# A change to a kernel

A Trainium2 kernel in raw Bass for eight cores. Each change is traced through the code before it is run; then its result is given, and at the end why.

## The inputs

From the reference program:

~~~python
kernel_name = 'mk_seq_postln_d1_jaxref_1024_4cdcf6'
def setup_inputs(seed: int = 0):
    np.random.seed(seed)
    _w = jnp.asarray
    def _L0_attn_setup():
        import jax, jax.numpy as jnp
        import numpy as np
        D_MODEL = 1024
        N_HEADS = 16
        def get_freqs(seq, n_dim):
            inv = 1.0 / 10000.0 ** (jnp.arange(0, n_dim, 2, dtype=jnp.float32) / n_dim)
            pos = jnp.arange(seq, dtype=jnp.float32)
            return pos[:, None] * inv[None, :]
        def rope(x, freq):
            xf = x.astype(jnp.float32)
            x1 = xf[..., 0::2]
            x2 = xf[..., 1::2]
            cos = jnp.cos(freq)[None, :, None, :]
            sin = jnp.sin(freq)[None, :, None, :]
            r1 = x1 * cos - x2 * sin
            r2 = x1 * sin + x2 * cos
            out = jnp.stack([r1, r2], axis=-1).reshape(x.shape)
            return out.astype(x.dtype)
        key = jax.random.key(seed)
        k1, k2, k3, k4, k5 = jax.random.split(key, 5)
        batch, seq = (2, 2048)
        x = jax.random.normal(k1, (batch, seq, D_MODEL), dtype=jnp.float16)
        scale = jnp.float16(0.02)
        qw = jax.random.normal(k2, (D_MODEL, D_MODEL), dtype=jnp.float16) * scale
        kw = jax.random.normal(k3, (D_MODEL, D_MODEL), dtype=jnp.float16) * scale
        vw = jax.random.normal(k4, (D_MODEL, D_MODEL), dtype=jnp.float16) * scale
        ow = jax.random.normal(k5, (D_MODEL, D_MODEL), dtype=jnp.float16) * scale
        return {'x': x, 'qw': qw, 'kw': kw, 'vw': vw, 'ow': ow}
    _L0_attn_in = _L0_attn_setup()
    def _L0_ffn_setup():
        import jax, jax.numpy as jnp
        import numpy as np
        H = 1024
        I = 4096
        E = 4
        LN_EPS = 1e-12
        def _layer_norm(x, gamma, beta, eps=LN_EPS):
            mu = jnp.mean(x, axis=-1, keepdims=True)
            var = jnp.mean(jnp.square(x - mu), axis=-1, keepdims=True)
            return (x - mu) * jax.lax.rsqrt(var + eps) * gamma + beta
        key = jax.random.key(seed)
        ks = jax.random.split(key, 8)
        B, S = (4, 512)
        scale = 0.02
        return {'hidden_states': jax.random.normal(ks[0], (B, S, H), jnp.float32), 'W_router': jax.random.normal(ks[1], (H, E), jnp.float32) * scale, 'W1': jax.random.normal(ks[2], (E, H, I), jnp.float32) * scale, 'b1': jax.random.normal(ks[3], (E, I), jnp.float32) * scale, 'Wo': jax.random.normal(ks[4], (I, H), jnp.float32) * scale, 'bo': jax.random.normal(ks[5], (H,), jnp.float32) * scale, 'ln_gamma': jnp.ones((H,), jnp.float32), 'ln_beta': jnp.zeros((H,), jnp.float32)}
    _L0_ffn_in = _L0_ffn_setup()
    _d = {
        "L0_attn_x": _L0_attn_in["x"],
        "L0_attn_qw": _L0_attn_in["qw"],
        "L0_attn_kw": _L0_attn_in["kw"],
        "L0_attn_vw": _L0_attn_in["vw"],
        "L0_attn_ow": _L0_attn_in["ow"],
        "L0_ffn_W_router": _L0_ffn_in["W_router"],
        "L0_ffn_W1": _L0_ffn_in["W1"],
        "L0_ffn_b1": _L0_ffn_in["b1"],
        "L0_ffn_Wo": _L0_ffn_in["Wo"],
        "L0_ffn_bo": _L0_ffn_in["bo"],
        "L0_ffn_ln_gamma": _L0_ffn_in["ln_gamma"],
        "L0_ffn_ln_beta": _L0_ffn_in["ln_beta"],
    }
    _x0 = _d["L0_attn_x"]
    _d["L0_attn_x"] = jax.random.normal(jax.random.fold_in(jax.random.key(seed), 1), (16, 2048, 1024), dtype=_x0.dtype)
    del _x0
    return _d
~~~

## The kernel

This version passes the check below. Parts that the changes do not touch are left out, as marked.

~~~python
import numpy as np
import concourse.bass as bass
import concourse.mybir as mybir
from concourse.bass_utils import run_bass_kernel_spmd
F32 = mybir.dt.float32
F16 = mybir.dt.float16
I32 = mybir.dt.int32
U8 = mybir.dt.uint8
AF = mybir.ActivationFunctionType
ALU = mybir.AluOpType
AX = mybir.AxisListType
D = 1024
S = 2048
# ... lines 14 to 16 left out
NH = 16
NCH = 8
TG = 512
NTG = S // TG
NP = NH // 2
NGR = NTG * NP
NE = 4
DFF = 4096
NIC = DFF // 128
SCALE = 1.0 / 32.0
# ... lines 27 to 30 left out
NSMALL = 3
NB = NBIG + NSMALL
# ... lines 33 to 39 stand in the diff
    def __init__(self, nc, base, lo, hi):
        self.nc, self.base, self.at, self.hi = nc, base, lo, hi
    def alloc(self, name, shape, dtype):
        per_part = int(np.prod(shape[1:])) * mybir.dt.size(dtype)
        h = self.nc.alloc_sbuf_tensor_at(name, list(shape), dtype, offset=self.base + self.at)
        self.at += (per_part + 31) // 32 * 32
        assert self.at <= self.hi, (name, self.at, self.hi)
        return h
def build():
    nc = bass.Bass("TRN2", target_bir_lowering=False)
    xT_d = nc.dram_tensor("xT", [D, T], F16, kind="ExternalInput").ap()
    xrows_d = nc.dram_tensor("xrows", [T, D], F16, kind="ExternalInput").ap()
    qw_d = nc.dram_tensor("qwq", [4, 128, NCH * 256], F16, kind="ExternalInput").ap()
    kw_d = nc.dram_tensor("kwq", [4, 128, NCH * 256], F16, kind="ExternalInput").ap()
    vw_d = nc.dram_tensor("vwh", [2, 128, NCH * 512], F16, kind="ExternalInput").ap()
    ow_d = nc.dram_tensor("oww", [D, D], F16, kind="ExternalInput").ap()
    wrb_d = nc.dram_tensor("wrb", [128, NE * D], F32, kind="ExternalInput").ap()
    w1_d = nc.dram_tensor("w1r", [NIC, 4, 128, 1024], F32, kind="ExternalInput").ap()
    b1_d = nc.dram_tensor("b1c", [128, 128], F32, kind="ExternalInput").ap()
# ... lines 59 to 66 left out
    gd_d = nc.dram_tensor("gd", [NST, 128, NIC, 2, 128], F16, kind="Internal").ap()
# ... lines 68 to 75 left out
    att_d = nc.inline_tensor(att_np.astype(np.float16), "att_c")
    id32_d = nc.inline_tensor(np.eye(128, dtype=np.float32), "id32_c")
    pp = np.arange(128, dtype=np.float32)
    parts = [("first", np.array([4.0, 3.0, 2.0, 1.0])), ("c256", 256.0 * np.arange(1, 17)),
# ... lines 80 to 89 left out
    kc_d = nc.inline_tensor(np.ascontiguousarray(kc_np), "kc_c")
    tri_np = np.concatenate([np.triu(np.ones((128, 128)), 1), np.ones((128, 128))], axis=1)
    tri_d = nc.inline_tensor(tri_np.astype(np.float16), "tri_c")
    backing = nc.alloc_sbuf_tensor("backing", [128, CAP], U8)
    base = nc.lookup_mloc(backing).addr
    RP = Region(nc, base, 0, FREE0)
# ... lines 96 to 109 stand in the diff
    RA = Region(nc, base, FREE0, E0)
    qT_s = [RA.alloc(f"qT{p}", [128, S], F16) for p in range(NP)]
    kT_s = [RA.alloc(f"kT{p}", [128, S], F16) for p in range(NP)]
    vp_s = RA.alloc("vp", [128, 16 * 1040], F16)
    RX = Region(nc, base, E0, E1)
    xts_s = RX.alloc("xts", [128, NCH * S], F16)
    rt1_s = RX.alloc("rt1", [128, 2 * TG], F32)
    RX = Region(nc, base, E1, CAP)
    wqk_s = [[RX.alloc(f"w{n}{i}", [128, NCH * 256], F16) for n in "qk"] for i in range(2)]
    wv_s = RX.alloc("wv", [128, NCH * 512], F16)
    ccs_s = RX.alloc("ccs", [128, S], F32)
    sss_s = RX.alloc("sss", [128, S], F32)
# ... lines 122 to 130 stand in the diff
    sq16a_s = nc.alloc_sbuf_tensor_at("sq16a", [128, D], F16, offset=base + RE.at)
    t32_s = RE.alloc("t32", [128, TG], F32)
# ... lines 133 to 139 stand in the diff
    X0 = RF.at
    xh_s = RF.alloc("xh", [128, NCH * SLOTS], F16)
    XL0 = RF.at
    xl_s = RF.alloc("xl", [128, NCH * SLOTS], F16)
# ... lines 144 to 147 left out
    X1 = RF.at
    w1t_s = [[RF.alloc(f"w1t{i}_{k}", [128, NE * 128], F16) for k in range(16)]
# ... lines 150 to 152 left out
    G0 = RF.at
    gf_s = [RF.alloc(f"gf{i}", [128, 256], F32) for i in range(3)]
    gst_s = [RF.alloc(f"gst{i}", [128, 512], F16) for i in range(3)]
    b1b_s = RF.alloc("b1b", [128, NB * NIC], F32)
# ... lines 157 to 162 stand in the diff
    ge_s = RR.alloc("ge", [128, NT * NE], F32)
    mx_s = RR.alloc("mx", [128, NT], F32)
    oh_s = RR.alloc("oh", [128, NT * NE], F32)
    ohh_s = RR.alloc("ohh", [128, NT * NE], F16)
    tot_s = RR.alloc("tot", [128, NT * NE], F32)
    cum_s = RR.alloc("cum", [128, NT * NE], F32)
    rk_s = RR.alloc("rk", [128, NT * NE], F32)
    wk_s = RR.alloc("wk", [128, NT * NE], F32)
    sm_s = RR.alloc("sm", [128, 256], F32)
    cmp_s = RR.alloc("cmp", [128, 64], F32)
    be_s = RR.alloc("be", [128, NB * NE], F32)
    bw_s = RR.alloc("bw", [128, NB * NE], F32)
    slotf_s = RR.alloc("slotf", [128, NT], F32)
    sloti_s = RR.alloc("sloti", [128, 3 * NT], I32)
    hl_s = RR.alloc("hl", [128, 2 * NT], F32)
    ohl_s = RR.alloc("ohl", [128, NT * 128], F16)
    eq_s = RR.alloc("eq", [128, NT * NST], F32)
    rh_s = RR.alloc("rh", [128, NT * 2 * NST], F16)
    idf_s = RR.alloc("idf", [128, 4 * NST], F32)
    b1w_s = RR.alloc("b1w", [128, NB * NIC], F32)
# ... lines 183 to 185 left out
    woh_s = RW.alloc("woh", [128, NIC * D], F16)
    wol_s = RW.alloc("wol", [128, NIC * D], F16)
    y_s = [RW.alloc(f"y{i}", [128, D], F32) for i in range(2)]
    sq16_s = RW.alloc("sq16", [128, D], F16)
    gt_s = [nc.alloc_sbuf_tensor_at(f"gt{i}", [128, NIC * 256], F16,
                                    offset=base + X1 + i * 16384) for i in range(2)]
    gam_s, bet_s = [nc.alloc_sbuf_tensor_at(n, [128, D], F32,
                                            offset=base + X1 + 32768 + i * 4096)
                    for i, n in enumerate(("gams", "bets"))]
    bo_s = nc.alloc_sbuf_tensor_at("bos", [128, D], F32, offset=base + G0)
    PA = nc.alloc_psum_tensor("PA", [128, 2048], F32)
    PB = nc.alloc_psum_tensor("PB", [128, 1024], F32)
    PC = nc.alloc_psum_tensor("PC", [128, 1024], F32)
    def sem(name):
        return nc.alloc_semaphore(name=f"sem_{name}")
    d_const = sem("d_const")
# ... lines 202 to 207 left out
    d_rc = sem("d_rc")
# ... lines 209 to 218 left out
    mx_t, mx_v, negc_v, crow_t, crow_k = (sem("mx_t"), sem("mx_v"), sem("negc_v"), sem("crow_t"),
                                          sem("crow_k"))
    sc_t, exp_s, hi_s, hi_v, lo_p, lo_v, pv_t = (
        sem("sc_t"), sem("exp_s"), sem("hi_s"), sem("hi_v"), sem("lo_p"), sem("lo_v"), sem("pv_t"))
    raw_k, rc_v, mul_v, atl_v = sem("raw_k"), sem("rc_v"), sem("mul_v"), sem("atl_v")
    ow_t, z_v, ms_s, var_v, rt_s, x1_v = (sem("ow_t"), sem("z_v"), sem("ms_s"), sem("var_v"),
# ... lines 225 to 237 left out
    def group(s, g):
        return s * NGR + g
    def n_units(g):
        return 4 * (g // NP) + 4
    def unit0(s, g):
        qg, p = g // NP, g % NP
        return s * 320 + NP * 2 * qg * (qg + 1) + p * n_units(g)
    def unit_cols(g, kt):
        return max(0, kt - 4 * (g // NP)) * 128
    def on_act(n):
        return n % 4 != 3
    def acts(n):
# ... lines 250 to 265 stand in the diff
    def bin_tiles(b):
        return [2 * b, 2 * b + 1] if b < NBIG else [NBIG + b]
    def bin_cols(b):
# ... lines 269 to 275 stand in the diff
                        in_=xT_d[:, s * S:(s + 1) * S].rearrange("(d p) t -> p d t", p=128)
                        ).then_inc(d_xts, 16)
        def wqk_load(s, qd):
            if 4 * s + qd >= 2:
                E.wait_ge(proj_t, 32 * s + 8 * (qd - 1))
            for w, src in enumerate((qw_d, kw_d)):
                E.dma_start(out=wqk_s[qd % 2][w][:], in_=src[qd]).then_inc(d_wqk[qd % 2], 16)
        def rotated_out(s, qd, w):
            n = (s * 4 + qd) * 2 + w
            E.wait_ge(rope_v, 4 * (n + 1))
            for j in range(2):
                dst = (qT_s, kT_s)[w][2 * qd + j]
                for hh in range(2):
                    for eo in range(2):
                        r = 64 * j + 32 * hh
                        E.dma_start(out=dst[64 * hh + 32 * eo:64 * hh + 32 * eo + 32, :],
                                    in_=ro_s[w][r:r + 32, eo * S:(eo + 1) * S]
                                    ).then_inc(d_ro[w], 16)
        def sums_out(s, g):
            G = group(s, g)
            E.wait_ge(raw_k, G + 1)
# ... lines 297 to 303 left out
        def recips_back(s, g):
            G = group(s, g)
# ... lines 306 to 308 left out
            E.wait_ge(d_rs, 16 * (G + 1))
            if G:
# ... lines 311 to 318 stand in the diff
                E.dma_start(out=xrow_s[t % 2][:], in_=xrows_d[t * 128:(t + 1) * 128, :]
                            ).then_inc(d_xrow[t % 2], 16)
        for s in range(NSEQ):
            if s == 0:
                xts_load(0)
            else:
                E.wait_ge(pv_t, 320 * s)
                E.wait_ge(lo_v, 80 * s)
# ... lines 327 to 329 left out
                E.wait_ge(ow_t, 16 * s)
            wqk_load(s, 0)
            E.dma_start(out=wv_s[:], in_=vw_d[0]).then_inc(d_wv, 16)
            for dst, srcp in ((ccs_s, cc_d.ap()), (sss_s, ss_d.ap())):
                E.dma_start(out=dst[:], in_=srcp).then_inc(d_cs, 16)
# ... lines 335 to 349 left out
            E.dma_start(out=ow_s[:].rearrange("p (d t) -> p d t", d=NP),
                        in_=ow_d.rearrange("(d p) t -> p d t", p=128)).then_inc(d_ow, 16)
# ... lines 352 to 364 stand in the diff
                E.wait_ge(sll_v, 2 * (k - 1))
            E.dma_start(out=stage_s[k % 2][:], in_=w1_d[k // 4, k % 4]).then_inc(d_slab[k % 2], 16)
# ... lines 367 to 375 left out
        def g_load(st):
            b = st // 2 if st < 2 * NBIG else st - NBIG
            last = (NIC - 1) * NB + b
            for i in range(3):
                n = (last - i) // 3 + 1
# ... lines 381 to 383 left out
            elif st == 1:
# ... lines 385 to 391 left out
        for k in range(NIC):
# ... lines 393 to 399 left out
            elif k == 16:
                g_load(1)
        E.wait_ge(wol_k, NIC)
        for dst, srcp in ((gam_s, gam_d), (bet_s, bet_d)):
            E.dma_start(out=dst[:], in_=srcp).then_inc(d_tail, 16)
        for st in range(2, NST):
            g_load(st)
    def pool_prog(E):
        def lows(s, g, kt):
            n = unit0(s, g) + kt
            if on_act(n):
# ... lines 411 to 420 stand in the diff
            for g in range(NGR):
                for kt in range(n_units(g)):
                    lows(s, g, kt)
                if bursts(g) is not None:
                    for tt in range(4):
                        t = s * 16 + bursts(g) * 4 + tt
# ... lines 427 to 457 left out
        E.dma_start(out=bo_s[:], in_=bo_d).then_inc(d_bo, 16)
# ... lines 459 to 480 left out
                out_scatter(st - 1)
        out_scatter(NST - 1)
# ... lines 483 to 489 stand in the diff
            if w == 0 and tg == 0:
                E.wait_ge(d_wqk[qd % 2], 32 * (2 * s + qd // 2 + 1))
            if u >= 2:
                E.wait_ge(rope_rd, u - 1)
            for dc in range(NCH):
                rhs = xts_s[:, dc * S + tg * TG:dc * S + (tg + 1) * TG]
                for eo in range(2):
                    mm = E.matmul(ps[:, eo * 512:(eo + 1) * 512],
                                  wqk_s[qd % 2][w][:, dc * 256 + eo * 128:dc * 256 + eo * 128 + 128],
                                  rhs, start=(dc == 0), stop=(dc == NCH - 1))
            mm.then_inc(proj_t, 1)
        def v_task(s, half, tt):
            u = s * 32 + half * 16 + tt
            ps = PB[:, (u % 2) * 512:(u % 2) * 512 + 512]
            if tt == 0:
                E.wait_ge(d_wv, 16 * (2 * s + half + 1))
            if u >= 2:
                E.wait_ge(vev_s, u - 1)
            for dc in range(NCH):
                mm = E.matmul(ps, xts_s[:, dc * S + tt * 128:dc * S + (tt + 1) * 128],
                              wv_s[:, dc * 512:(dc + 1) * 512],
                              start=(dc == 0), stop=(dc == NCH - 1))
            mm.then_inc(vproj_t, 1)
        def max_task(s, g, k):
            G, qg, p = group(s, g), g // NP, g % NP
            j, ch = k // (qg + 1), k % (qg + 1)
            n = unit0(s, g) + k
            q0 = qg * 512 + j * 128
# ... lines 518 to 525 stand in the diff
                              kT_s[p][r, ch * 512:ch * 512 + w], start=True, stop=(ch < qg),
                              tile_position=(64 * h, 0))
            if ch == qg:
                for h in range(2):
                    mm = E.matmul(PC[:, h * 512 + 128 * j:h * 512 + 128 * j + 128], id64_s,
                                  mskq_s, start=False, stop=True)
            mm.then_inc(mx_t, 1)
# ... lines 533 to 541 stand in the diff
        def scores(s, g, kt):
            G, qg, p = group(s, g), g // NP, g % NP
            n = unit0(s, g) + kt
            c0 = unit_cols(g, kt)
            ps = PA[:, (n % 2) * 1024:(n % 2) * 1024 + 1024]
            if n >= 2:
                E.wait_ge(exp_s, n - 1)
# ... lines 549 to 555 stand in the diff
                         qT_s[p][r, qg * 512 + c0:qg * 512 + 512], start=True, stop=False,
# ... lines 557 to 563 stand in the diff
                    mm = E.matmul(ps[:, h * 512 + c0:h * 512 + c0 + 128], id64_s, mskt_s,
                                  start=False, stop=True)
            mm.then_inc(sc_t, 1)
        def values(s, g, kt):
            G, p = group(s, g), g % NP
            n = unit0(s, g) + kt
            c0 = unit_cols(g, kt)
            if kt == 0 and G:
                E.wait_ge(raw_k, G)
            for lo in range(2):
                if on_act(n):
# ... lines 575 to 581 stand in the diff
                                  src[:, h * 512 + c0:h * 512 + 512], start=(kt == 0 and lo == 0),
                                  stop=(kt == n_units(g) - 1 and lo == 1))
            mm.then_inc(pv_t, 1)
        def values_back(s, g, i, first):
            while i < LAG and g > first:
# ... lines 587 to 611 stand in the diff
                    for tg in range(NTG):
                        qk_task(s, qd, w, tg)
                        v_task(s, qd // 2, (qd % 2) * 8 + w * 4 + tg)
            E.wait_ge(vev_s, 32 * (s + 1))
# ... lines 616 to 640 stand in the diff
        E.matmul(PA[:, 0:128], tri_s[:, 0:128], ohh_s[:], start=True, stop=True)
        E.matmul(PA[:, 512:640], tri_s[:, 128:256], ohh_s[:], start=True,
                 stop=True).then_inc(rank_t, 1)
        E.wait_ge(rh_v, 1)
        for t in range(NT):
            mm = E.matmul(PB[:, 0:2 * NST], ohl_s[:, t * 128:(t + 1) * 128],
                          rh_s[:, t * 2 * NST:(t + 1) * 2 * NST],
                          start=(t == 0), stop=(t == NT - 1))
        mm.then_inc(id_t, 1)
        E.wait_ge(id_v, 1)
        def bin_transposes(b):
            for st in bin_tiles(b):
                PX = (PB, PC)[st % 2]
# ... lines 654 to 656 left out
                for c in range(NCH):
                    mm = E.transpose(PX[:, c * 128:(c + 1) * 128],
                                     rows_s[st % 2][:, c * 128:(c + 1) * 128], id32_s[:])
                mm.then_inc(tr_t, 1)
# ... lines 661 to 666 left out
        for ic in range(NIC):
# ... lines 668 to 670 left out
            for b in range(NB):
                G = ic * NB + b
                c0, n = bin_cols(b)
# ... lines 674 to 680 left out
                ps = PA[:, (G % 4) * 512:(G % 4) * 512 + n]
# ... lines 682 to 684 left out
                for dc in range(NCH):
                    wh = w1t_s[ip][2 * dc][:, bass.ds(off, 128)]
                    wl = w1t_s[ip][2 * dc + 1][:, bass.ds(off, 128)]
                    xh = xTh_s[dc][:, c0:c0 + n]
                    xl = xTl_s[dc][:, c0:c0 + n]
                    E.matmul(ps, wh, xh, start=(dc == 0), stop=False)
                    E.matmul(ps, wh, xl, start=False, stop=False)
                    mm = E.matmul(ps, wl, xh, start=False, stop=(dc == NCH - 1))
                mm.then_inc(ff_t, 1)
# ... lines 694 to 700 left out
        bank = (PA[:, 0:1024], PA[:, 1024:2048], PB[:, :], PC[:, :])
        for st in range(NST):
            ps, g = bank[st % 4], gt_s[st % 2]
            if st >= 4:
                E.wait_ge(tz_v, st - 3)
            for ic in range(NIC):
# ... lines 707 to 713 left out
                for j in (0, 512):
                    E.matmul(ps[:, j:j + 512], gh, woh_s[:, ic * D + j:ic * D + j + 512],
                             start=(ic == 0), stop=False)
                for j in (0, 512):
                    E.matmul(ps[:, j:j + 512], gh, wol_s[:, ic * D + j:ic * D + j + 512],
                             start=False, stop=False)
                for j in (0, 512):
                    mm = E.matmul(ps[:, j:j + 512], gl, woh_s[:, ic * D + j:ic * D + j + 512],
                                  start=False, stop=(ic == NIC - 1))
            mm.then_inc(y_t, 1)
    def scalar_prog(E):
        E.wait_ge(k_eps, 1)
        def exps(s, g, kt):
            n = unit0(s, g) + kt
# ... lines 728 to 743 stand in the diff
            E.wait_ge(pv_t, unit0(s, g) + n_units(g))
            if G >= 3:
                E.wait_ge(mul_v, G - 2)
            E.activation(raw_s[G % 3][:], PB[0:65, :], AF.Copy).then_inc(raw_k, 1)
# ... lines 748 to 754 stand in the diff
            for half in range(2):
                for tt in range(16):
                    u = s * 32 + half * 16 + tt
                    E.wait_ge(vproj_t, u + 1)
                    E.activation(
                        vp_s[:, tt * 1040 + half * 520:tt * 1040 + half * 520 + 520]
                        .rearrange("p (h c) -> p h c", c=65)[:, :, 0:64],
                        PB[:, (u % 2) * 512:(u % 2) * 512 + 512]
                        .rearrange("p (h c) -> p h c", c=64), AF.Copy).then_inc(vev_s, 1)
            E.wait_ge(rope_v, 32 * (s + 1))
# ... lines 765 to 777 stand in the diff
                    result_out(s, g)
                    first = g + 1
                    for tt in range(4):
                        t = s * 16 + bursts(g) * 4 + tt
                        E.wait_ge(z_v, t + 1)
# ... lines 783 to 790 left out
        def w1_high(ic):
            if ic >= 2:
                E.wait_ge(ff_t, (ic - 1) * NB)
            for dc in range(NCH):
                k = ic * 4 + dc // 2
                E.wait_ge(d_slab[k % 2], 16 * (k // 2 + 1))
                E.activation(w1t_s[ic % 2][2 * dc][:],
                             stage_s[k % 2][:, dc % 2 * 512:dc % 2 * 512 + 512],
                             AF.Copy).then_inc(slh_s, 1)
        def high_rows(b):
            for st in bin_tiles(b):
                PX = (PB, PC)[st % 2]
                E.wait_ge(tr_t, st + 1)
                E.activation(xh_all[:, :, st * 128:(st + 1) * 128],
                             PX[:, :].rearrange("p (d c) -> p d c", c=128),
                             AF.Copy).then_inc(trh_s, 1)
        E.wait_ge(d_rc, 48)
        w1_high(0)
        E.wait_ge(lg_v, NT)
        high_rows(0)
        for ic in range(NIC):
            if ic + 1 < NIC and ic:
                w1_high(ic + 1)
            for b in range(NB):
# ... lines 815 to 824 left out
                E.activation(gf_s[G % 3][:, 0:n], PA[:, (G % 4) * 512:(G % 4) * 512 + n], AF.Gelu,
                             bias=b1b_s[:, b * NIC + ic:b * NIC + ic + 1]).then_inc(gel_s, 1)
                E.wait_ge(gel_s, G + 1)
                E.activation(
                    gst_s[G % 3][:, 0:2 * n].rearrange("p (t h c) -> p t h c", h=2, c=128)[:, :, 0],
                    gf_s[G % 3][:, 0:n].rearrange("p (t c) -> p t c", c=128),
                    AF.Copy).then_inc(gh_s, 1)
# ... lines 832 to 834 left out
        for k in range(NIC):
            E.wait_ge(d_slab[k % 2], 16 * (NIC * 2 + k // 2 + 1))
            E.activation(woh_s[:, k * D:(k + 1) * D], stage_s[k % 2][:], AF.Copy).then_inc(woh_k, 1)
# ... lines 838 to 855 left out
    def route(E):
# ... lines 857 to 859 left out
            return ap.unsqueeze(1).broadcast_to([128, NT, NE])
        small = [sm_s[:, 4 * i:4 * i + 4] for i in range(40)]
        (n4, f4, r4, key, rank, top, fcum, fst, bpos, c4, q4, qcum, qst, u4, d4, f256, a256,
         delta) = small[:18]
        one = sm_s[:, 200:208]
        E.wait_ge(d_rc, 48)
        for t in range(NT):
            E.wait_ge(d_xr[t % 4], 16 * (t // 4 + 1))
            for e in range(NE):
                r = E.scalar_tensor_tensor(junk_s[e][:], xr_s[t % 4][:], 1.0,
                                           wrb_s[:, e * D:(e + 1) * D], ALU.mult, ALU.mult,
# ... lines 871 to 878 left out
        E.tensor_tensor(te(ge_s), te(ge_s), per_e(kc("first")), ALU.mult)
# ... lines 880 to 887 left out
        E.tensor_copy(tot_s[:], PA[:, 512:640])
# ... lines 889 to 893 left out
        E.tensor_tensor(rk_s[:], PA[:, 0:128], cum_s[:], ALU.add)
        E.tensor_copy(n4, te(cum_s)[:, NT - 1, :])
        E.drain()
        E.tensor_tensor(rk_s[:], rk_s[:], tot_s[:], ALU.subtract)
# ... lines 898 to 909 left out
        E.tensor_tensor(fst, fcum, f4, ALU.subtract)
# ... lines 911 to 971 left out
        be = be_s[:].rearrange("p (b e) -> p b e", e=NE)
# ... lines 973 to 1000 left out
        for e in range(NE):
            E.tensor_tensor(b1w if e else bb, be[:, :, e].unsqueeze(2).broadcast_to([128, NB, NIC]),
                            b1_s[:, e * NIC:(e + 1) * NIC].unsqueeze(1).broadcast_to([128, NB, NIC]),
# ... lines 1004 to 1011 left out
        E.tensor_copy(a, PB[:, NST:2 * NST])
        E.drain()
        E.scalar_tensor_tensor(v, PB[:, 0:NST], 128.0, a, ALU.mult, ALU.add)
        E.drain()
        E.scalar_tensor_tensor(w, v, 0.0, kc("past"), ALU.is_equal, ALU.mult)
        E.tensor_scalar(a, v, 1.0, 0.0, ALU.subtract, ALU.max)
# ... lines 1018 to 1022 left out
        E.drain().then_inc(id_v, 1)
# ... lines 1024 to 1030 stand in the diff
            cols = slice(tg * TG, (tg + 1) * TG)
            E.wait_ge(proj_t, u + 1)
            E.tensor_tensor(both(rt1_s), ps, ccs_s[:, cols].unsqueeze(1).broadcast_to([128, 2, TG]),
                            ALU.mult)
            E.tensor_tensor(both(rt2_s), ps, sss_s[:, cols].unsqueeze(1).broadcast_to([128, 2, TG]),
# ... lines 1036 to 1040 left out
            E.tensor_tensor(ro_s[w][:, cols], rt1_s[:, 0:TG], rt2_s[:, TG:2 * TG], ALU.subtract)
            E.tensor_tensor(ro_s[w][:, S + tg * TG:S + (tg + 1) * TG], rt1_s[:, TG:2 * TG],
                            rt2_s[:, 0:TG], ALU.add).then_inc(rope_v, 1)
            E.drain()
        def max_part(s, g, k):
            qg = g // NP
            j, ch = k // (qg + 1), k % (qg + 1)
# ... lines 1048 to 1054 stand in the diff
            E.drain()
# ... lines 1056 to 1076 stand in the diff
            E.wait_ge(d_sl, 16 * (G + 1))
            if G >= 2:
                E.wait_ge(d_rs, 16 * (G - 1))
            E.reciprocal(sm_rc[G % 2][:], sm_in[G % 2][:]).then_inc(rc_v, 1)
        def normalize(s, g):
            G, p = group(s, g), g % NP
            E.wait_ge(d_bc, 16 * (G + 1))
            raw = raw_s[G % 3]
            E.tensor_tensor(t32_s[0:64, :], raw[0:64, 0:512], bc_s[:, 0:512], ALU.mult)
            E.tensor_tensor(t32_s[64:128, :], raw[0:64, 512:1024], bc_s[:, 512:1024],
                            ALU.mult).then_inc(mul_v, 1)
            E.drain()
            if g >= NP:
                E.wait_ge(ow_t, s * 16 + 4 * (g // NP))
            E.tensor_copy(athi_s[p][:], t32_s[:])
            E.drain()
            E.tensor_tensor(atlo_s[p][:], t32_s[:], athi_s[p][:], ALU.subtract).then_inc(atl_v, 1)
            E.drain()
        def residual_norm(s, k):
# ... lines 1096 to 1102 stand in the diff
                    E.wait_ge(d_x1st[t % 2], 16 * (t // 2))
                E.scalar_tensor_tensor(z[:], ps, 1.0, xrow_s[t % 2][:], ALU.mult, ALU.add,
                                       accum_out=vec_s[:, 8:9]).then_inc(z_v, 1)
                E.wait_ge(ms_s, t + 1)
                E.scalar_tensor_tensor(vec_s[:, 3:4], vec_s[:, 10:11], 1.0 / D, vec_s[:, 2:3],
                                       ALU.mult, ALU.subtract).then_inc(var_v, 1)
# ... lines 1109 to 1112 left out
                E.tensor_scalar(z[:], z[:], vec_s[:, 1:2], vec_s[:, 5:6], ALU.subtract,
                                ALU.mult).then_inc(x1_v, 1)
        for s in range(NSEQ):
            E.wait_ge(d_cs, 32 * (s + 1))
            for qd in range(4):
                for w in range(2):
                    for tg in range(NTG):
                        rotate(s, qd, w, tg)
            E.wait_ge(vev_s, 32 * (s + 1))
            E.memset(vp_s[:, :].rearrange("p (t c) -> p t c", c=1040)[:, :, 64::65],
# ... lines 1123 to 1150 stand in the diff
            if ic >= 2:
                E.wait_ge(ff_t, (ic - 1) * NB)
            for dc in range(NCH):
                E.wait_ge(slh_s, ic * NCH + dc + 1)
                E.tensor_tensor(w1t_s[ic % 2][2 * dc + 1][:],
                                stage_s[(ic * 4 + dc // 2) % 2][:, dc % 2 * 512:dc % 2 * 512 + 512],
                                w1t_s[ic % 2][2 * dc][:], ALU.subtract).then_inc(sll_v, 1)
        def low_rows(b):
            for st in bin_tiles(b):
                PX = (PB, PC)[st % 2]
                E.wait_ge(trh_s, st + 1)
                E.tensor_tensor(xl_all[:, :, st * 128:(st + 1) * 128],
                                PX[:, :].rearrange("p (d c) -> p d c", c=128),
                                xh_all[:, :, st * 128:(st + 1) * 128],
                                ALU.subtract).then_inc(trl_v, 1)
        w1_low(0)
        low_rows(0)
        for ic in range(NIC):
            if ic + 1 < NIC and ic:
                w1_low(ic + 1)
            for b in range(NB):
# ... lines 1172 to 1177 left out
                E.tensor_tensor(g2[:, :, 1],
                                gf_s[G % 3][:, 0:n].rearrange("p (t c) -> p t c", c=128),
                                g2[:, :, 0], ALU.subtract).then_inc(gl_v, 1)
# ... lines 1181 to 1183 left out
        for k in range(NIC):
            E.wait_ge(woh_k, k + 1)
            E.tensor_tensor(wol_s[:, k * D:(k + 1) * D], stage_s[k % 2][:],
                            woh_s[:, k * D:(k + 1) * D], ALU.subtract).then_inc(wol_k, 1)
        E.wait_ge(d_tail, 32)
        bank = (PA[:, 0:1024], PA[:, 1024:2048], PB[:, :], PC[:, :])
        for st in range(NST):
# ... lines 1191 to 1196 left out
            E.scalar_tensor_tensor(vec_s[:, 3:4], vec_s[:, 13:14], 1.0 / D, vec_s[:, 2:3],
                                   ALU.mult, ALU.subtract).then_inc(tvar_v, 1)
# ... lines 1199 to 1207 left out
            E.scalar_tensor_tensor(vec_s[:, 3:4], vec_s[:, 15:16], 1.0 / D, vec_s[:, 2:3],
                                   ALU.mult, ALU.subtract).then_inc(ovar_v, 1)
# ... lines 1210 to 1232 left out
def _stage_inputs(inputs):
# ... lines 1234 to 1240 left out
    b1 = np.asarray(inputs["L0_ffn_b1"])
# ... lines 1242 to 1287 left out
~~~

## The check

Each version is built for the chip and then run in the instruction-level simulator with its race detector on. The run must end, and the outputs must be finite and agree with the reference within bounds. A version can fail by a data race, a semaphore race, a deadlock, NaN or inf, wrong values, a read of memory that it has not written, or a refusal by the build. The simulator fills memory that was never written with NaN and refuses most reads of bytes that still belong to an earlier tile. The race detector takes semaphore waits and drains, with what follows from them, as order. Queue order serves between TensorE's matmuls and transposes, except in the row-tile case below; on another engine it does not order a compute instruction's write after an earlier compute instruction's read, whatever the distance. It also counts as data races, when nothing orders them, two engines on one PSUM bank and 32-partition quadrant, reads included; two matmuls from different row tiles of one tiling mode into one bank and quadrant; and two Pool instructions in which different Q7 cores both read or both write the same 16 partitions, the cores being counted from each operand's start partition. A wait on an engine's compute instruction covers its earlier compute instructions. Most reads of SBUF or PSUM bytes last written under another tensor's name are refused, padding included.

## Change 1, to the kernel above

~~~diff
--- before.py
+++ after.py
@@ -33,7 +33,7 @@
 NST = 2 * NBIG + NSMALL
 SLOTS = 128 * NST
 CAP = 205312
-FREE0 = 3456
+FREE0 = 3072
 E0 = FREE0 + 65536 + 33280
 E1 = E0 + 36864
 class Region:
@@ -96,14 +96,13 @@
     attc_s = RP.alloc("attc", [128, 640], F16)
     id16_s, id64_s, mskt_s, mskq_s, ones_s = (attc_s[:, 128 * i:128 * i + 128] for i in range(5))
     id32_s = RP.alloc("id32", [128, 128], F32)
-    b1_s = RP.alloc("b1", [128, 128], F32)
     vec_s = RP.alloc("vecs", [128, 32], F32)
     eps5_s = RP.alloc("eps5", [128, 1], F32)
     eps12_s = RP.alloc("eps12", [128, 1], F32)
     idg_s = RP.alloc("idg", [128, NST], I32)
     ids_s = RP.alloc("ids", [128, NST], I32)
     bexp_s = RP.alloc("bexp", [128, NB], I32)
-    mxc_s = RP.alloc("mxc", [128, 32], F32)
+    mxc_s = [RP.alloc(f"mxc{i}", [128, 32], F32) for i in range(2)]
     negc_s = RP.alloc("negc", [128, 8], F16)
     sm_in = [RP.alloc(f"smin{i}", [128, 8], F32) for i in range(2)]
     sm_rc = [RP.alloc(f"smrc{i}", [128, 8], F32) for i in range(2)]
@@ -122,9 +121,9 @@
     rt2_s = RX.alloc("rt2", [128, 2 * TG], F32)
     ro_s = [RX.alloc(f"ro{n}", [128, 2 * S], F16) for n in "qk"]
     RE = Region(nc, base, E0, E1)
-    e32_s = [RE.alloc(f"e32_{i}", [128, 1024], F32) for i in range(4)]
-    ehi_s = [RE.alloc(f"ehi_{i}", [128, 1024], F16) for i in range(5)]
-    elo_s = [RE.alloc(f"elo_{i}", [128, 1024], F16) for i in range(5)]
+    e32_s = [RE.alloc(f"e32_{i}", [128, 1024], F32) for i in range(3)]
+    ehi_s = [RE.alloc(f"ehi_{i}", [128, 1024], F16) for i in range(6)]
+    elo_s = [RE.alloc(f"elo_{i}", [128, 1024], F16) for i in range(6)]
     RE = Region(nc, base, E1, CAP)
     raw_s = [RE.alloc(f"raw{i}", [65, 1024], F32) for i in range(3)]
     bc_s = RE.alloc("bc", [64, 1024], F32)
@@ -133,7 +132,7 @@
     athi_s = [RE.alloc(f"athi{p}", [128, TG], F16) for p in range(NP)]
     atlo_s = [RE.alloc(f"atlo{p}", [128, TG], F16) for p in range(NP)]
     ow_s = RE.alloc("ow", [128, NP * D], F16)
-    crow_s = [RE.alloc(f"crow{i}", [65, TG], F16) for i in range(2)]
+    crow_s = [RE.alloc(f"crow{i}", [65, TG], F16) for i in range(3)]
     xrow_s = [RE.alloc(f"xrow{i}", [128, D], F16) for i in range(2)]
     z_s = [RE.alloc(f"z{i}", [128, D], F32) for i in range(2)]
     RF = Region(nc, base, FREE0, CAP)
@@ -157,6 +156,7 @@
     RR = Region(nc, base, XL0, X1)
     wrb_s = RR.alloc("wrbs", [128, NE * D], F32)
     junk_s = [RR.alloc(f"junk{e}", [128, D], F32) for e in range(NE)]
+    b1_s = RR.alloc("b1", [128, 128], F32)
     kc_s = RR.alloc("kc", [128, kc_np.shape[1]], F32)
     tri_s = RR.alloc("tri", [128, 256], F16)
     lg_s = RR.alloc("lg", [128, NT * NE], F32)
@@ -250,16 +250,23 @@
         return n + 1 - (n + 1) // 4
     def both(t):
         return t[:, :].rearrange("p (h c) -> p h c", h=2)
+    TASKS = [(g, k) for g in range(NGR) for k in range(n_units(g))]
+    def done_tasks(g, i):
+        qg, m = g // NP, g % NP * n_units(g) + i
+        return min(320, unit0(0, g) + i + 4 * qg + 8 + m // (8 * (qg + 1)))
     def tasks(g, i):
-        if g + 1 == NGR:
-            return range(0)
-        nt, nu = n_units(g + 1), n_units(g) - 2
-        return range(i * nt // nu, (i + 1) * nt // nu) if i < nu else range(0)
+        return TASKS[done_tasks(g, i):done_tasks(g, i + 1)]
+    def ready(g, i, after):
+        m = unit0(0, g) + i - after
+        if m < 0:
+            return []
+        gg, k = TASKS[m]
+        return [a for a, b in tasks(gg, k) if b == n_units(a) - 1]
     def bursts(g):
         if g == NGR - 1:
             return NTG - 1
-        return g // NP - 1 if g % NP == 0 and g else None
-    LAG = 3
+        return g // NP - 1 if g % NP == 1 and g > NP else None
+    LAG = 4
     def kc(name):
         o, n = KO[name]
         return kc_s[:, o:o + n]
@@ -269,7 +276,7 @@
         return (256 * b, 256) if b < NBIG else (256 * NBIG + 128 * (b - NBIG), 128)
     NG = NIC * NB
     def sync_prog(E):
-        for dst, srcp in ((attc_s, att_d.ap()), (id32_s, id32_d.ap()), (b1_s, b1_d)):
+        for dst, srcp in ((attc_s, att_d.ap()), (id32_s, id32_d.ap())):
             E.dma_start(out=dst[:], in_=srcp).then_inc(d_const, 16)
         def xts_load(s):
             E.dma_start(out=xts_s[:].rearrange("p (d t) -> p d t", d=NCH),
@@ -311,8 +318,8 @@
                 E.wait_ge(mul_v, G)
             E.dma_start(out=bc_s[:], in_=rec_d[G % 2:G % 2 + 1, :].broadcast_to([64, 1024])
                         ).then_inc(d_bc, 16)
-        def residual_rows(s, k):
-            for tt in range(4):
+        def residual_rows(s, k, half):
+            for tt in (2 * half, 2 * half + 1):
                 t = s * 16 + 4 * k + tt
                 if t >= 2:
                     E.wait_ge(z_v, t - 1)
@@ -352,13 +359,17 @@
             for g in range(NGR):
                 sums_out(s, g)
                 recips_back(s, g)
-                if g % NP == NP - 1:
-                    residual_rows(s, g // NP)
+                if g % NP == 6:
+                    residual_rows(s, g // NP, 0)
+                elif g == NGR - 1:
+                    residual_rows(s, NTG - 1, 1)
+                elif g % NP == 0 and g:
+                    residual_rows(s, g // NP - 1, 1)
         for i in range(2):
             E.wait_ge(d_x1st[i], 16 * 8 * NSEQ)
         E.wait_ge(ow_t, 16 * NSEQ)
         E.wait_ge(z_v, 16 * NSEQ)
-        for dst, srcp in ((wrb_s, wrb_d), (kc_s, kc_d.ap()), (tri_s, tri_d.ap())):
+        for dst, srcp in ((wrb_s, wrb_d), (b1_s, b1_d), (kc_s, kc_d.ap()), (tri_s, tri_d.ap())):
             E.dma_start(out=dst[:], in_=srcp).then_inc(d_rc, 16)
         def w1_load(k):
             if k >= 2:
@@ -411,10 +422,10 @@
                 c0 = unit_cols(g, kt)
                 E.wait_ge(exp_s, n + 1)
                 E.wait_ge(hi_s, acts(n))
-                if n >= 5:
-                    E.wait_ge(pv_t, n - 4)
-                E.tensor_tensor(both(elo_s[n % 5])[:, :, c0:512], both(e32_s[n % 4])[:, :, c0:512],
-                                both(ehi_s[n % 5])[:, :, c0:512], ALU.subtract).then_inc(lo_p, 1)
+                if n >= 6:
+                    E.wait_ge(pv_t, n - 5)
+                E.tensor_tensor(both(elo_s[n % 6])[:, :, c0:512], both(e32_s[n % 3])[:, :, c0:512],
+                                both(ehi_s[n % 6])[:, :, c0:512], ALU.subtract).then_inc(lo_p, 1)
         for s in range(NSEQ):
             E.wait_ge(vproj_t, 32 * (s + 1))
             E.wait_ge(rope_v, 32 * (s + 1))
@@ -483,7 +494,7 @@
         for i in range(2):
             E.wait_ge(d_out[i], 16 * ((NST - i + 1) // 2))
     def tensor_prog(E):
-        E.wait_ge(d_const, 16 * 3)
+        E.wait_ge(d_const, 16 * 2)
         def qk_task(s, qd, w, tg):
             u = s * 32 + qd * 8 + w * 4 + tg
             ps = PA[:, (u % 2) * 1024:(u % 2) * 1024 + 1024]
@@ -518,8 +529,6 @@
             w = 512 if ch < qg else 128 * (j + 1)
             if n:
                 E.wait_ge(mx_v, n)
-            if k == 0:
-                E.wait_ge(crow_k, G)
             for h in range(2):
                 r = slice(64 * h, 64 * h + 64)
                 mm = E.matmul(PC[:, h * 512:h * 512 + w], qT_s[p][r, q0:q0 + 128],
@@ -533,9 +542,11 @@
         def shift_rows(s, g):
             G = group(s, g)
             E.wait_ge(negc_v, G + 1)
+            if G:
+                E.wait_ge(crow_k, 2 * G)
             for h in range(2):
                 for j in range(4):
-                    mm = E.matmul(PC[64 * h:64 * h + 1, 128 * j:128 * j + 128],
+                    mm = E.matmul(PB[96:97, 512 * h + 128 * j:512 * h + 128 * j + 128],
                                   negc_s[:, 4 * h + j:4 * h + j + 1], id16_s,
                                   start=True, stop=True)
             mm.then_inc(crow_t, 1)
@@ -549,7 +560,7 @@
                 if on_act(n - 2):
                     E.wait_ge(hi_s, acts(n - 2))
             if kt == 0:
-                E.wait_ge(crow_k, G + 1)
+                E.wait_ge(crow_k, 2 * (G + 1))
             for h in range(2):
                 r = slice(64 * h, 64 * h + 64)
                 E.matmul(ps[:, h * 512 + c0:h * 512 + 512], kT_s[p][r, kt * 128:(kt + 1) * 128],
@@ -557,7 +568,7 @@
                          tile_position=(64 * h, 0))
             for h in range(2):
                 mm = E.matmul(ps[:, h * 512 + c0:h * 512 + 512], ones_s[64 * h:64 * h + 1, :],
-                              crow_s[G % 2][64 * h:64 * h + 1, c0:512], start=False,
+                              crow_s[G % 3][64 * h:64 * h + 1, c0:512], start=False,
                               stop=(kt < 4 * qg), tile_position=(64 * h, 0))
             if kt >= 4 * qg:
                 for h in range(2):
@@ -575,7 +586,7 @@
                     E.wait_ge(lo_p if lo else hi_s, acts(n))
                 else:
                     E.wait_ge(lo_v if lo else hi_v, (n + 1) // 4)
-                src = (elo_s if lo else ehi_s)[n % 5]
+                src = (elo_s if lo else ehi_s)[n % 6]
                 for h in range(2):
                     v0 = kt * 1040 + 65 * (2 * p + h)
                     mm = E.matmul(PB[0:65, h * 512 + c0:h * 512 + 512], vp_s[:, v0:v0 + 65],
@@ -587,25 +598,47 @@
                 g, i = g - 1, i + n_units(g - 1)
             if i >= LAG:
                 values(s, g, i - LAG)
-        def output_rows(s, k):
-            E.wait_ge(atl_v, group(s, NP * (k + 1)))
+        def output_part(tt, ps, pairs):
+            for c in pairs:
+                for lo in range(2):
+                    at = (atlo_s if lo else athi_s)[c][:, tt * 128:(tt + 1) * 128]
+                    for jg in range(2):
+                        mm = E.matmul(ps[:, jg * 512:(jg + 1) * 512], at,
+                                      ow_s[:, c * D + jg * 512:c * D + (jg + 1) * 512],
+                                      start=(c == 0 and lo == 0), stop=(c == NP - 1 and lo == 1))
+            return mm
+        def output_rows(s, g, k, first):
+            last = unit0(s, g) + n_units(g)
+            t = s * 16 + 4 * k
+            early = NP if k < NTG - 1 else NP - 2
+            E.wait_ge(atl_v, group(s, NP * k) + early)
             E.wait_ge(d_ow, 16 * (s + 1))
-            for tt in range(4):
-                ps = (PA[:, 0:1024], PA[:, 1024:2048], PC[:, :], PB[:, :])[tt]
-                if tt == 3:
-                    E.wait_ge(raw_k, group(s, NGR if k == NTG - 1 else NP * (k + 1) + 1))
-                for c in range(NP):
-                    for lo in range(2):
-                        at = (atlo_s if lo else athi_s)[c][:, tt * 128:(tt + 1) * 128]
-                        for jg in range(2):
-                            mm = E.matmul(ps[:, jg * 512:(jg + 1) * 512], at,
-                                          ow_s[:, c * D + jg * 512:c * D + (jg + 1) * 512],
-                                          start=(c == 0 and lo == 0),
-                                          stop=(c == NP - 1 and lo == 1))
+            E.wait_ge(mx_v, s * 320 + done_tasks(g, n_units(g)))
+            mm = output_part(0, PC, range(early))
+            if k < NTG - 1:
                 mm.then_inc(ow_t, 1)
+            for i in range(n_units(g), n_units(g) + LAG):
+                values_back(s, g, i, first)
+            E.wait_ge(exp_s, last)
+            E.wait_ge(hi_s, acts(last - 1))
+            if k < NTG - 1:
+                output_part(1, PA[:, 0:1024], range(NP)).then_inc(ow_t, 1)
+                output_part(2, PA[:, 1024:2048], range(NP)).then_inc(ow_t, 1)
+                E.wait_ge(z_v, t + 1)
+                output_part(3, PC, range(NP)).then_inc(ow_t, 1)
+                E.wait_ge(z_v, t + 3)
+            else:
+                output_part(1, PA[:, 0:1024], range(early))
+                output_part(2, PA[:, 1024:2048], range(early))
+                E.wait_ge(raw_k, group(s, g) + 1)
+                output_part(3, PB, range(early))
+                E.wait_ge(atl_v, group(s, g) + 1)
+                for tt, ps in enumerate((PC[:, :], PA[:, 0:1024], PA[:, 1024:2048], PB[:, :])):
+                    output_part(tt, ps, range(early, NP)).then_inc(ow_t, 1)
         for s in range(NSEQ):
             if s > 0:
                 E.wait_ge(z_v, 16 * s)
+                E.wait_ge(raw_k, NGR * s)
             E.wait_ge(d_xts, 16 * (s + 1))
             for qd in range(4):
                 for w in range(2):
@@ -616,25 +649,25 @@
             E.wait_ge(vone_v, s + 1)
             for w in range(2):
                 E.wait_ge(d_ro[w], 16 * 32 * (s + 1))
-            for k in range(n_units(0)):
-                max_task(s, 0, k)
-            shift_rows(s, 0)
+            for g in range(2):
+                for k in range(n_units(g)):
+                    max_task(s, g, k)
+                shift_rows(s, g)
             first = 0
             for g in range(NGR):
                 nu = n_units(g)
                 for i in range(nu):
                     scores(s, g, i)
+                    for a in ready(g, i, 2):
+                        shift_rows(s, a)
                     values_back(s, g, i, first)
-                    for k in tasks(g, i):
-                        max_task(s, g + 1, k)
-                    if i == nu - 2 and g + 1 < NGR:
-                        shift_rows(s, g + 1)
+                    if g == first and i == 0 and g:
+                        E.wait_ge(z_v, s * 16 + 4 * bursts(g - 1) + 4)
+                    for a, k in tasks(g, i):
+                        max_task(s, a, k)
                 if bursts(g) is not None:
-                    for i in range(nu, nu + LAG):
-                        values_back(s, g, i, first)
-                    output_rows(s, bursts(g))
+                    output_rows(s, g, bursts(g), first)
                     first = g + 1
-                    E.wait_ge(z_v, s * 16 + 4 * bursts(g) + 4)
         E.wait_ge(oh_v, 1)
         E.wait_ge(z_v, 16 * NSEQ)
         E.wait_ge(d_rc, 48)
@@ -728,16 +761,16 @@
             c0 = unit_cols(g, kt)
             ps = both(PA[:, (n % 2) * 1024:(n % 2) * 1024 + 1024])[:, :, c0:512]
             E.wait_ge(sc_t, n + 1)
-            if n >= 4:
-                if on_act(n - 4):
-                    E.wait_ge(lo_p, acts(n - 4))
+            if n >= 3:
+                if on_act(n - 3):
+                    E.wait_ge(lo_p, acts(n - 3))
                 else:
-                    E.wait_ge(lo_v, (n - 3) // 4)
-            E.activation(both(e32_s[n % 4])[:, :, c0:512], ps, AF.Exp, scale=SCALE).then_inc(exp_s, 1)
+                    E.wait_ge(lo_v, (n - 2) // 4)
+            E.activation(both(e32_s[n % 3])[:, :, c0:512], ps, AF.Exp, scale=SCALE).then_inc(exp_s, 1)
             if on_act(n):
-                if n >= 5:
-                    E.wait_ge(pv_t, n - 4)
-                E.activation(both(ehi_s[n % 5])[:, :, c0:512], ps, AF.Exp,
+                if n >= 6:
+                    E.wait_ge(pv_t, n - 5)
+                E.activation(both(ehi_s[n % 6])[:, :, c0:512], ps, AF.Exp,
                              scale=SCALE).then_inc(hi_s, 1)
         def result_out(s, g):
             G = group(s, g)
@@ -748,7 +781,9 @@
         def shift_out(s, g):
             G = group(s, g)
             E.wait_ge(crow_t, G + 1)
-            E.activation(crow_s[G % 2][:], PC[0:65, 0:512], AF.Copy).then_inc(crow_k, 1)
+            for h in range(2):
+                E.activation(crow_s[G % 3][64 * h:64 * h + 1, :],
+                             PB[96:97, 512 * h:512 * h + 512], AF.Copy).then_inc(crow_k, 1)
         for s in range(NSEQ):
             if s > 0:
                 E.wait_ge(pv_t, 320 * s)
@@ -765,13 +800,14 @@
             for w in range(2):
                 E.wait_ge(d_ro[w], 16 * 32 * (s + 1))
             shift_out(s, 0)
+            shift_out(s, 1)
             first = 0
             for g in range(NGR):
                 nu = n_units(g)
                 for i in range(nu):
-                    if i == nu - 1 and g + 1 < NGR:
-                        shift_out(s, g + 1)
                     exps(s, g, i)
+                    for a in ready(g, i, 3):
+                        shift_out(s, a)
                     if i == LAG - 1 and g > first:
                         result_out(s, g - 1)
                 if bursts(g) is not None:
@@ -1024,7 +1060,7 @@
     def vector_prog(E):
         E.memset(eps5_s[:], LN_EPS_OUT)
         E.memset(eps12_s[:], LN_EPS_IN).then_inc(k_eps, 1)
-        E.wait_ge(d_const, 16 * 3)
+        E.wait_ge(d_const, 16 * 2)
         def rotate(s, qd, w, tg):
             u = s * 32 + qd * 8 + w * 4 + tg
             ps = both(PA[:, (u % 2) * 1024:(u % 2) * 1024 + 1024])
@@ -1048,7 +1084,7 @@
             w = 512 if ch < qg else 128 * (j + 1)
             n = unit0(s, g) + k
             E.wait_ge(mx_t, n + 1)
-            E.tensor_reduce(mxc_s[:].rearrange("p (h j c) -> p h j c", h=2, j=4)[:, :, j, ch],
+            E.tensor_reduce(mxc_s[g % 2][:].rearrange("p (h j c) -> p h j c", h=2, j=4)[:, :, j, ch],
                             both(PC)[:, :, 0:w], AX.X, ALU.max).then_inc(mx_v, 1)
         def max_all(s, g):
             G = group(s, g)
@@ -1056,21 +1092,21 @@
             if G:
                 E.wait_ge(crow_t, G)
             E.tensor_reduce(negc_s[:].rearrange("p (h j) -> p h j", h=2),
-                            mxc_s[:].rearrange("p (h j c) -> p h j c", h=2, j=4)[:, :, :, 0:g // NP + 1],
+                            mxc_s[g % 2][:].rearrange("p (h j c) -> p h j c", h=2, j=4)[:, :, :, 0:g // NP + 1],
                             AX.X, ALU.max, negate=True).then_inc(negc_v, 1)
             E.drain()
         def halves(s, g, kt):
             n = unit0(s, g) + kt
             if not on_act(n):
                 c0 = unit_cols(g, kt)
-                hi = both(ehi_s[n % 5])[:, :, c0:512]
-                e = both(e32_s[n % 4])[:, :, c0:512]
+                hi = both(ehi_s[n % 6])[:, :, c0:512]
+                e = both(e32_s[n % 3])[:, :, c0:512]
                 E.wait_ge(exp_s, n + 1)
-                if n >= 5:
-                    E.wait_ge(pv_t, n - 4)
+                if n >= 6:
+                    E.wait_ge(pv_t, n - 5)
                 E.tensor_copy(hi, e).then_inc(hi_v, 1)
                 E.wait_ge(hi_v, (n + 1) // 4)
-                E.tensor_tensor(both(elo_s[n % 5])[:, :, c0:512], e, hi,
+                E.tensor_tensor(both(elo_s[n % 6])[:, :, c0:512], e, hi,
                                 ALU.subtract).then_inc(lo_v, 1)
         def reciprocals(s, g):
             G = group(s, g)
@@ -1096,7 +1132,7 @@
             for tt in range(4):
                 t = s * 16 + k * 4 + tt
                 z = z_s[t % 2]
-                ps = (PA[:, 0:1024], PA[:, 1024:2048], PC[:, :], PB[:, :])[tt]
+                ps = (PC[:, :], PA[:, 0:1024], PA[:, 1024:2048], PC[:, :] if k < NTG - 1 else PB[:, :])[tt]
                 E.wait_ge(ow_t, t + 1)
                 E.wait_ge(d_xrow[t % 2], 16 * (t // 2 + 1))
                 if t >= 2:
@@ -1123,28 +1159,27 @@
                      1.0).then_inc(vone_v, 1)
             for w in range(2):
                 E.wait_ge(d_ro[w], 16 * 32 * (s + 1))
-            for k in range(n_units(0)):
-                max_part(s, 0, k)
-            max_all(s, 0)
+            for g in range(2):
+                for k in range(n_units(g)):
+                    max_part(s, g, k)
+                max_all(s, g)
             for g in range(NGR):
                 nu = n_units(g)
                 for i in range(nu):
-                    if i == nu - 2 and g + 1 < NGR:
-                        max_all(s, g + 1)
                     halves(s, g, i)
-                    for k in tasks(g, i):
-                        max_part(s, g + 1, k)
+                    for a, k in tasks(g, i):
+                        max_part(s, a, k)
+                        if k == n_units(a) - 1:
+                            max_all(s, a)
                 if g:
                     reciprocals(s, g - 1)
-                if g >= 2 and (g - 1) % NP:
+                if g >= 2:
                     normalize(s, g - 2)
+                if g == NGR - 1:
+                    reciprocals(s, g)
+                    normalize(s, g - 1)
+                    normalize(s, g)
                 if bursts(g) is not None:
-                    if g == NGR - 1:
-                        reciprocals(s, g)
-                        normalize(s, g - 1)
-                        normalize(s, g)
-                    else:
-                        normalize(s, g - 1)
                     residual_norm(s, bursts(g))
         route(E)
         def w1_low(ic):
~~~

### Trace

1. Hunks in order.
- FREE0 goes 3456 to 3072; E0 and E1 move down with it.
- `b1_s` leaves RP; `mxc_s` becomes two tensors.
- e32 goes from 4 to 3 buffers, ehi and elo from 5 to 6.
- `crow_s` goes from 2 to 3.
- `b1_s` is reallocated in RR, the region XL0 to X1.
- New helpers `TASKS`, `done_tasks`, `ready`; `tasks` gets a new body; `bursts` moves from g%8==0 to g%8==1; LAG is 4.
- sync: `d_const` loses the b1 load, `residual_rows` is halved, and the `d_rc` loop gains `(b1_s, b1_d)`.
- Pool, ACT and DVE: moduli 6 and 3 in lows, exps and halves.
- PE: `d_const` wait 32; the shift rows move from PC to PB partition 96; `crow_k` counts two per group; `output_rows` is split.
- ACT: `shift_out` is two one-row copies, placed by `ready(g, i, 3)`.
- DVE: `d_const` 32, `max_all` after each group's last part, a new PSUM order in `residual_norm`, `normalize` for every g >= 2.

2. Space. RE from E0: 3*4096 + 6*2048 + 6*2048 = 36864 = E1 - E0, an exact fit. RE from E1: raw 12288, bc 4096, t32 2048, athi 8192, atlo 8192, ow 16384, crow 3072, xrow 4096, z 8192, in all 66560. E1 = 3072 + 98816 + 36864 = 138752, and the sum is 205312 = CAP, which `assert self.at <= self.hi` admits. RP loses 512 bytes and gains 128, and its limit drops by the same 384. RR grows by 512 bytes; its total hangs on left-out constants, so no sum is formed.

3. Does the lookahead ever reach a group too late? `done_tasks(0,0)` = 8, which is groups 0 and 1, done in the prologue. Unit 3 gives done 12, so group 2 finishes there, with `shift_rows` at unit 5 and `shift_out` at unit 6, before unit 8. Group 8 (tasks 32..39): unit 28 has done(7,1) = 29+8+3 = 40; rows at 30, out at 31, scores at 32. Group 24 ends at 208: done reaches it in unit 188, rows 190, out 191, start 192. The seam agrees: done(7,4) = 32+8+4 = 44 and done(8,0) = 32+12 = 44. In time throughout.

4. `crow_s[G % 3]` reuse: a finished group is at most g+2, so `shift_rows(G)` is issued after the scores of G-3. ACT waits `crow_t`, which a matmul raises, and a wait on an engine's compute instruction covers its earlier compute instructions. `negc_s` is guarded by `wait_ge(crow_t, G)`, and PB row 96 by `wait_ge(crow_k, 2 * G)`. Only rows 0 and 64 of crow are written, and only those are read. Closed.

5. PB[96:97] against the open accumulation in PB[0:65]: does its `start=True` clear bits there? The Trainium skill's PSUM page makes the zero region the bank times the quadrants written; 65 rows take quadrants 0 to 2 and row 96 takes quadrant 3. The ACT read of row 96 beside values writes also sits in another quadrant, which that page calls clean. Start partition 96 is a legal column tile. `wait_ge(vev_s, 32 * (s + 1))` orders the earlier v_task readers.

6. e32 with three buffers: n=3 reuses unit 0 and waits `lo_p` acts(0) = 1; n=6 reuses unit 3 and waits `lo_v` (6-2)//4 = 1. Right. ehi and elo: unit 6 waits `pv_t` 1, which is unit 0's values. On PE, values(n-6) stands in unit n-2, ahead of scores(n), so nothing circles.

7. Burst at g=9, k=0: `atl_v` 8 needs normalize(7), which DVE does at g=9. PC is first cleared by `mx_v` done_tasks; PA by `exp_s` last and `hi_s`. Part 3 on PC waits z_v t+1. Next scores on PA follow z_v t+3, and the next max task waits `4 * bursts(g - 1) + 4`. Sync at g=8 blocks on z_v 1 for row t=2; the burst needs nothing from sync after recips_back(8). normalize(8) waits ow_t 4 at g=10, after the burst. Last burst: atl 30, then `raw_k` 32 before PB, then atl 32. sync reaches sums_out(31) after rows 12 and 13, whose z_v 11 and 12 came from the burst at g=25. No cycle found.

8. The moved b1 load. `d_const` now carries two DMAs and both `d_const` waits read `16 * 2`. On the other side:
`for dst, srcp in ((wrb_s, wrb_d), (b1_s, b1_d), (kc_s, kc_d.ap()), (tri_s, tri_d.ap())): E.dma_start(...).then_inc(d_rc, 16)`.
That is four DMAs, 64 in total. Do the waits follow? PE keeps `E.wait_ge(d_rc, 48)` as a context line of the diff; ACT has `E.wait_ge(d_rc, 48)` before `w1_high(0)`; `route` has `E.wait_ge(d_rc, 48)`. None was altered.

9. What 48 means now. The four DMAs are issued back to back with no wait between them. The DMA page of the Trainium skill says completion is not FIFO on an issuing engine, and that with DMAs sharing a semaphore in flight a later one's partial counts can fill an earlier wait. So 48 can be reached by any three of the four, or by parts of all four. Different increments can meet the same wait, on every schedule.

10. What stands behind it: `route` reads `wrb_s` and `kc("first")`, later `b1_s`; PE reads `tri_s` in `E.matmul(PA[:, 0:128], tri_s[:, 0:128], ...)`. None of the `d_rc` waits proves the fourth load landed. Each reader sits behind the ambiguous wait. The old count, 3*16 = 48, was the full total, so the ambiguity comes with this change.

11. Weighing. The attention rearrangement closes wherever its printed lines decide; its riskiest new access, PB row 96, closes on quadrants. The certain fault is `d_rc`: 64 posted, 48 awaited on three engines. The wait itself is met before any read behind it, so a semaphore race is the forecast, with a data race on `tri_s`, `b1_s` or another of the four loads as the next candidate.

Verdict before the run: it fails with a semaphore race (chance of passing: 4 in 100).

### Result

The version failed with a semaphore race.

~~~text
SemaphoreRace: Activation (I-67037) waits for semaphore $117 sem_d_rc >= 48, which can be met by SP (I-1119) (incremented it to 16), SP (I-1120) (incremented it to 32), SP (I-1121) (incremented it to 48) and also by SP (I-1120) (incremented it to 32), SP (I-1121) (incremented it to 48), SP (I-1122) (incremented it to 64): on hardware the wait may pass after either.
~~~

## Trying a fix

Steps 8 and 9 found it: SP's I-1119 to I-1122 carry sem_d_rc to 64, so Activation's >= 48 is ambiguous. Moving b1 to d_const restores 48 as the full count for every d_rc wait; `route` then awaits d_const 48 for b1_s.

~~~diff
--- before.py
+++ after.py
@@ -370,5 +370,6 @@
         E.wait_ge(ow_t, 16 * NSEQ)
         E.wait_ge(z_v, 16 * NSEQ)
-        for dst, srcp in ((wrb_s, wrb_d), (b1_s, b1_d), (kc_s, kc_d.ap()), (tri_s, tri_d.ap())):
+        E.dma_start(out=b1_s[:], in_=b1_d).then_inc(d_const, 16)
+        for dst, srcp in ((wrb_s, wrb_d), (kc_s, kc_d.ap()), (tri_s, tri_d.ap())):
             E.dma_start(out=dst[:], in_=srcp).then_inc(d_rc, 16)
         def w1_load(k):
@@ -899,4 +900,5 @@
          delta) = small[:18]
         one = sm_s[:, 200:208]
+        E.wait_ge(d_const, 16 * 3)
         E.wait_ge(d_rc, 48)
         for t in range(NT):
~~~

Three loads again make d_rc 48. The third d_const increment follows SP's final ow_t and z_v waits, hence the early d_const waits for 32 on PE and DVE; it cannot meet them. DVE's new wait counts all three and covers the printed b1_s reads. Space is unchanged. The remaining risk is a left-out reader of b1_s on another engine, or an attention fault hidden by this message; the trace's checks make both unlikely. Chance of passing: 87 in 100.

The patched version passed the check.

The pass is the simulator's; the patched version was not run on a chip. The patch cures the fault: `d_rc` 48 and `route`'s `d_const` 48 are both full totals. It gives up only the move of the b1 load to `d_rc`; `b1_s` stays in RR, and the early `d_const` waits stay at 32. A separate semaphore for the load, awaited in `route`, would serve too. No run tested the added wait alone.

## Why change 1 failed

The rule comes from the message (different increments can meet one wait) and from the Trainium skill's DMA page, as step 9 reads it.

On a chip too, by that page, the wait can pass with `wrb_s`, `b1_s`, `kc_s` or `tri_s` not fully landed. A chip was not run.

The trace in hindsight. Steps 8 and 9 decided it, with the right cause.

Step 7 has a false clause: "the burst needs nothing from sync after recips_back(8)". On PE its `z_v` waits reach t+3, which is three sums and needs row t=2; the fourth sum in `residual_norm` needs row t=3. `residual_rows(s, g // NP - 1, 1)` loads both rows after that call. Row t=2 waits only for z_v 1 and row t=3 only for z_v 2, so there is still no cycle.

Step 2 left the RR total unsummed, on left-out constants. The patched version keeps the rest of the change; that it builds settles the doubt about space, and its pass in the simulator settles there those about lookahead and PB row 96. The data race that step 11 names as next does not show there: the `d_rc` waits cover the other three loads, and the `d_const` wait in `route` covers b1.

To carry over. When a DMA is moved from one semaphore's load list to another's, recount both totals and check every wait on both semaphores, on each engine; a threshold below the new total no longer tells which loads have landed, unless the further increments are ordered after the wait, or after the increments that the wait counts.
